# A change to a kernel

A Trainium2 kernel in raw Bass. Each change is traced through the code before it is run; then its result is given, and at the end why.

## The inputs

The reference program's inputs, by name, type and shape:

~~~text
x: float32 [10000, 512]
src: int32 [5000]
dst: int32 [5000]
edge_attr_512: float32 [5000, 512]
L0_gnn_eps: float32 []
L0_gnn_W1: float32 [512, 1024]
L0_gnn_b1: float32 [1024]
L0_gnn_g1: float32 [1024]
L0_gnn_be1: float32 [1024]
L0_gnn_W2: float32 [1024, 512]
L0_gnn_b2: float32 [512]
L0_gnn_g2: float32 [512]
L0_gnn_be2: float32 [512]
L1_gnn_W1: float32 [512, 512]
L1_gnn_b1: float32 [512]
L1_gnn_W2: float32 [512, 512]
L1_gnn_b2: float32 [512]
L2_gnn_path_coeffs: float32 [64]
L2_gnn_path_indices: int32 [64, 3]
L3_gnn_WO_w: float32 [512, 512]
L3_gnn_WO_b: float32 [512]
L3_gnn_WI_w: float32 [512, 512]
L3_gnn_WI_b: float32 [512]
L3_gnn_WS_w: float32 [512, 512]
L3_gnn_WS_b: float32 [512]
L3_gnn_mlp_w: float32 [512, 1024]
L3_gnn_mlp_b: float32 [512]
L3_gnn_prelu_a: float32 [1]
~~~

## The kernel

This version passes the check below. Parts that the changes do not touch are left out, as marked.

~~~python
from contextlib import ExitStack
import numpy as np
import concourse.bass as bass
import concourse.mybir as mybir
F32 = mybir.dt.float32
F32R = mybir.dt.float32r
BF16 = mybir.dt.bfloat16
I32 = mybir.dt.int32
ALU = mybir.AluOpType
ACT = mybir.ActivationFunctionType
DS = bass.ds
P = 128
N = 10000
E = 5000
D = 512
# ... lines 16 to 18 left out
GT = 4
GR = GT * P
NG = -(-N // GR)
TAIL = N - (NG - 1) * GR
# ... lines 23 to 33 left out
SEG, EXT, PATHS = 16, 32, 64
# ... lines 35 to 37 left out
def load_group(eng, dst, dram, g, tail, sem, width=D):
    if not tail:
        eng.dma_start(dst, dram[DS(g * GR, GR), 0:width].rearrange("(k p) d -> p k d", p=P)).then_inc(sem, 16)
        return
    full = TAIL // P
    eng.dma_start(dst[:, 0:full], dram[g * GR:g * GR + full * P, 0:width].rearrange("(k p) d -> p k d", p=P)).then_inc(sem, 16)
    eng.dma_start(dst[0:TAIL - full * P, full], dram[g * GR + full * P:N, 0:width]).then_inc(sem, 16)
def store_group(eng, dram, src, g, tail, sem):
    if not tail:
        eng.dma_start(dram[DS(g * GR, GR), :].rearrange("(k p) d -> p k d", p=P), src).then_inc(sem, 16)
        return
    full = TAIL // P
    eng.dma_start(dram[g * GR:g * GR + full * P, :].rearrange("(k p) d -> p k d", p=P), src[:, 0:full]).then_inc(sem, 16)
    eng.dma_start(dram[g * GR + full * P:N, :], src[0:TAIL - full * P, full]).then_inc(sem, 16)
# ... lines 52 to 56 left out
        for group, nxt in zip(four, four[1:] + [first_of_next]):
# ... lines 58 to 66 left out
    for group, nxt in zip(rest, rest[1:] + [None]):
# ... lines 68 to 81 left out
def wait_uses(eng, sem, value):
    if not isinstance(value, int) or value > 0:
        eng.wait_ge(sem, value)
# ... lines 85 to 92 left out
def make_tables(nc, ctx):
    t = Tables()
    def sb(name, shape, dt):
        return ctx.enter_context(nc.sbuf_tensor(name, shape, dt))
# ... lines 97 to 101 left out
    t.same = [sb(f"same{q}", [P, ET, P], BF16) for q in range(2)]
# ... lines 103 to 119 left out
    t.seg_in = dram("seg_a", [TROWS, D])
    t.seg_dst = dram("seg_b", [TROWS, D])
    t.seg_src = dram("seg_c", [TROWS, D])
    t.y1 = dram("y1", [NG, P, HC, GR])
    t.y2 = dram("y2", [NG, P, DC, GR])
# ... lines 125 to 128 left out
def sort_edges(nc, t, src, dst):
    keys = (dst, src)
    with ExitStack() as ctx:
        ctx.enter_context(nc.cleanup_on_exit())
        def sb(name, shape, dt=F32):
            return ctx.enter_context(nc.sbuf_tensor(name, shape, dt))
# ... lines 135 to 147 left out
        before = sb("before", [NB, NB])
# ... lines 149 to 165 left out
        psum = [ctx.enter_context(nc.psum_tensor(f"sort_ps{i}", [P, 512], F32)) for i in range(8)]
        def sem(name):
            return nc.alloc_semaphore(name)
# ... lines 169 to 171 left out
        with nc.Block() as block:
            @block.sync
            def _(sp):
# ... lines 175 to 181 left out
                for q, table in enumerate((t.seg_in, t.seg_dst, t.seg_src)):
# ... lines 183 to 225 left out
            def _(a):
                for q in range(2):
                    with a.Fori(0, ET // 8) as i:
                        for b in range(2):
                            a.wait_ge(counted, 10 * q + 2 * i + b + 1)
                            a.sem_inc(fenced, 1)
                            nc.scalar.copy(count[:, q, :, DS(8 * i + 4 * b, 4)], psum[2 + 2 * q + b][0:NB, :].rearrange("p (t n) -> p n t", n=P)).then_inc(evacuated, 1)
# ... lines 233 to 268 left out
        with nc.Block() as block:
            @block.vector
            def _(v):
# ... lines 272 to 293 left out
                link(nc.vector.tensor_tensor(total[:, :, 1:P], endf[:, :, 1:P], endf[:, :, 0:P - 1], ALU.subtract))
                link(nc.vector.tensor_tensor(total[:, :, 0], endf[:, :, 0], offset[:], ALU.subtract))
# ... lines 296 to 321 left out
                link(nc.vector.scalar_tensor_tensor(rank[:], upto[:], -1.0, tie[:], ALU.add, ALU.subtract))
# ... lines 323 to 382 left out
def index_edges(nc, t, q):
    with ExitStack() as ctx:
        ctx.enter_context(nc.cleanup_on_exit())
        def sb(name, shape, dt=F32):
            return ctx.enter_context(nc.sbuf_tensor(f"{name}{q}", shape, dt))
        def sem(name):
            return nc.alloc_semaphore(f"{name}{q}")
# ... lines 390 to 398 left out
        psum = [ctx.enter_context(nc.psum_tensor(f"index{q}_ps{i}", [P, 4, P], F32)) for i in range(3)]
        back, ends, cut_got, made = sem("back"), sem("ends"), sem("cut_got"), sem("imade")
        step, ended, diagd, spread, same_made = sem("istep"), sem("iended"), sem("diagd"), sem("spread"), sem("same_made")
        with nc.Block() as block:
# ... lines 403 to 417 left out
            def _(v):
# ... lines 419 to 425 left out
                for four in range(ET // 4 + 1):
# ... lines 427 to 431 left out
                    if four:
                        v.wait_ge(spread, four)
                        keys = keyf[:, 4 * four - 4:4 * four].rearrange("p (t o) -> p t o", o=1).to_broadcast([P, 4, P])
                        nc.vector.tensor_tensor(t.same[q][:, 4 * four - 4:4 * four, :], psum[(four - 1) % 2][:], keys, ALU.is_equal).then_inc(same_made, 1)
# ... lines 436 to 450 left out
                link(nc.vector.tensor_tensor(destf[:], rowf[:], spare[:], ALU.subtract))
# ... lines 452 to 481 left out
def make_norm(nc, ctx, name):
    norm = Tables()
    def sb(what, shape):
        return ctx.enter_context(nc.sbuf_tensor(f"{name}_{what}", shape, F32))
# ... lines 486 to 488 left out
    norm.measured, norm.pooling, norm.pooled, norm.rooted, norm.step, norm.ready = (
        nc.alloc_semaphore(f"{name}_{s}") for s in ("measured", "pooling", "pooled", "rooted", "step", "ready"))
# ... lines 491 to 521 left out
def make_completion(nc, ctx, q, table, name, psum=None):
# ... lines 523 to 526 left out
    c.psum = ctx.enter_context(nc.psum_tensor(f"{name}_cut_ps", [P, D], F32)) if psum is None else psum
# ... lines 528 to 548 left out
def split_weights(nc, v, parts, raw, loaded, halved):
    v.wait_ge(loaded, 16 * len(parts))
    for n, ((_, high, low), view) in enumerate(zip(parts, raw)):
        nc.vector.tensor_copy(high, view).then_inc(halved, 1)
        v.wait_ge(halved, n + 1)
        nc.vector.tensor_tensor(low, view, high.bitcast(F32), ALU.subtract)
def complete_and_load(nc, t, name, tables, parts):
    with ExitStack() as ctx:
# ... lines 557 to 559 left out
        loaded, halved = nc.alloc_semaphore(f"{name}_loaded"), nc.alloc_semaphore(f"{name}_halved")
        with nc.Block() as block:
# ... lines 562 to 575 left out
            def _(v):
                for c in completions:
                    add_ends(nc, v, c)
                if parts:
                    split_weights(nc, v, parts, [view[:] for view in raw], loaded, halved)
def sum_segments(nc, t, rows, table, name, normed, times=None):
    q = 0
    with ExitStack() as ctx:
        ctx.enter_context(nc.cleanup_on_exit())
        def sb(what, shape, dt=F32):
            return ctx.enter_context(nc.sbuf_tensor(f"{name}_{what}", shape, dt))
        def sem(what):
            return nc.alloc_semaphore(f"{name}_{what}")
# ... lines 589 to 591 left out
        high, low = sb("high", [P, 2, GT, D], F32R), sb("low", [P, 2, GT, D], F32R)
        same = sb("same", [P, 2, GT, P], F32R)
        out = sb("out", [P, 2, GT, D])
        psum = [ctx.enter_context(nc.psum_tensor(f"{name}_ps{i}", [P, D], F32)) for i in range(8)]
        norm = make_norm(nc, ctx, name + "n") if normed else None
        indexed, sent = sem("indexed"), sem("sent")
        gathered, stored = [sem(f"gathered{p}") for p in range(2)], [sem(f"stored{p}") for p in range(2)]
        relued, halved, split, widened, summed, copied = (sem(s) for s in ("relued", "halved", "split", "widened", "summed", "copied"))
        used = relued if normed else split
        with nc.Block() as block:
# ... lines 602 to 613 left out
            def _(v):
                v.sem_inc(halved, TILE_CREDIT)
                v.sem_inc(split, TILE_CREDIT)
# ... lines 617 to 623 left out
                def body(g, par, i, nxt):
# ... lines 625 to 628 left out
                    v.wait_ge(summed, tiles_two_before(g))
                    for k in range(GT):
                        if normed:
                            v.wait_ge(relued, tile_done(g, k))
                        nc.vector.tensor_copy(high[:, par, k, :], z[:, par, k, :]).then_inc(halved, 1)
                    for k in range(GT):
                        v.wait_ge(halved, tile_done(g, k))
                        nc.vector.tensor_tensor(low[:, par, k, :], z[:, par, k, :], high[:, par, k, :].bitcast(F32), ALU.subtract).then_inc(split, 1)
                edge_groups(v, coefficients, body)
            @block.scalar
            def _(a):
                a.sem_inc(copied, TILE_CREDIT)
                a.sem_inc(widened, GROUP_CREDIT)
# ... lines 642 to 644 left out
                def prepare(g, par, i):
                    a.wait_ge(summed, tiles_two_before(g))
                    nc.scalar.copy(same[:, par], t.same[q][:, DS(g * GT, GT), :]).then_inc(widened, 1)
                    if normed:
                        norm_root(nc, a, norm, t, g, par, GT)
                        a.wait_ge(norm.ready, group_done(g))
                        a.wait_ge(split, tiles_two_before(g))
# ... lines 652 to 654 left out
                def body(g, par, i, nxt):
                    if nxt:
                        prepare(*nxt)
                    wait_uses(a, stored[par], 16 * i)
                    for k in range(GT):
                        a.wait_ge(summed, tile_done(g, k))
                        nc.scalar.copy(out[:, par, k, :], psum[4 * par + k][:]).then_inc(copied, 1)
                edge_groups(a, prepare, body)
            @block.tensor
            def _(pe):
                pe.sem_inc(summed, TILE_CREDIT)
                def body(g, par, i, nxt):
                    pe.wait_ge(widened, group_done(g))
                    pe.wait_ge(copied, tiles_two_before(g))
                    for k in range(GT):
                        pe.wait_ge(split, tile_done(g, k))
                        nc.tensor.matmul(psum[4 * par + k][:], same[:, par, k, :], low[:, par, k, :], start=True, stop=False)
                        nc.tensor.matmul(psum[4 * par + k][:], same[:, par, k, :], high[:, par, k, :], start=False, stop=True).then_inc(summed, 1)
                edge_groups(pe, nothing, body)
            @block.sync
            def _(sp):
                def store(g, par, i, nxt):
                    sp.wait_ge(copied, tile_done(g, GT - 1))
                    sp.dma_start(table[DS(g * GR, GR), :].rearrange("(k p) d -> p k d", p=P), out[:, par]).then_inc(stored[par], 16)
                edge_groups(sp, nothing, store)
                for par in range(2):
                    sp.wait_ge(stored[par], 16 * (EG // 2))
# ... lines 682 to 684 left out
def gin_up(nc, t, x, eps, w1, b1, stats):
    with ExitStack() as ctx:
        ctx.enter_context(nc.cleanup_on_exit())
        def sb(what, shape, dt=F32):
            return ctx.enter_context(nc.sbuf_tensor(f"up_{what}", shape, dt))
        def sem(what):
            return nc.alloc_semaphore(f"up_{what}")
        wh, wl = sb("wh", [P, DC, H], F32R), sb("wl", [P, DC, H], F32R)
        complete_and_load(nc, t, "upw", [(0, t.seg_in)], [(w1.rearrange("(c p) n -> p c n", p=P), wh[:], wl[:])])
        bias, own = sb("bias", [P, 1, HC]), sb("own", [P, 1])
        xin, agg, h = sb("x", [P, 2, GT, D]), sb("agg", [P, 2, GT, D]), sb("h", [P, 2, GT, D])
        ah, al = sb("ah", [P, 2, DC, GR], F32R), sb("al", [P, 2, DC, GR], F32R)
        y = sb("y", [P, HC, GR])
        index = sb("index", [P, 2, GT], I32)
        turn_ps = [ctx.enter_context(nc.psum_tensor(f"up_tps{i}", [P, DC, P], F32)) for i in range(4)]
        y_ps = [ctx.enter_context(nc.psum_tensor(f"up_yps{i}", [P, GR], F32)) for i in range(4)]
# ... lines 701 to 703 left out
        stored = [sem(f"stored{p}") for p in range(2)]
        relued, combined, turned, halved, split = (sem(s) for s in ("relued", "combined", "turned", "halved", "split"))
        produced, biased, measured = sem("produced"), sem("biased"), sem("measured")
        HALF = HC // 2
        with nc.Block() as block:
# ... lines 709 to 717 left out
            def _(pl):
                def fetch(g, par, i, slot, lap, tail):
# ... lines 720 to 724 left out
                    for k in range(tiles):
                        nc.gpsimd.indirect_dma_start(out=agg[:, par, k, :], out_offset=None, in_=t.seg_in,
# ... lines 727 to 729 left out
            def _(v):
                v.sem_inc(combined, TILE_CREDIT)
                v.sem_inc(split, TILE_CREDIT)
# ... lines 733 to 746 left out
                def lows(g, par, tail):
                    for k in range(tiles_of(tail)):
                        v.wait_ge(halved, tile_done(g, k))
                        cols = slice(k * P, (k + 1) * P)
                        nc.vector.tensor_tensor(al[:, par, :, cols], turn_ps[k][:], ah[:, par, :, cols].bitcast(F32), ALU.subtract).then_inc(split, 1)
                def measure_y(g, tail, chunks):
                    for m in chunks:
                        v.wait_ge(biased, HC * g + m + 5)
                        nc.vector.bn_stats(stats[:, m, DS(g, 1), :].rearrange("p o s -> p (o s)"), y[:, m, 0:(TAIL if tail else GR)]).then_inc(measured, 1)
# ... lines 756 to 767 left out
            def _(a):
                norm_credit_scalar(a, norm)
                a.sem_inc(relued, TILE_CREDIT)
                a.sem_inc(halved, TILE_CREDIT)
# ... lines 772 to 780 left out
                def highs(g, par, tail):
                    a.wait_ge(produced, HC * g + 4)
                    for k in range(tiles_of(tail)):
                        a.wait_ge(turned, tile_done(g, k))
                        nc.scalar.copy(ah[:, par, :, k * P:(k + 1) * P], turn_ps[k][:]).then_inc(halved, 1)
                def finish(g, i, tail, half):
                    cols = TAIL if tail else GR
                    wait_uses(a, stored[half], 16 * g)
# ... lines 789 to 793 left out
                    a.dma_start(t.y1[DS(g, 1), :, half * HALF:(half + 1) * HALF, 0:cols].rearrange("o p c n -> p (o c) n"),
                                y[:, half * HALF:(half + 1) * HALF, 0:cols]).then_inc(stored[half], 16)
# ... lines 796 to 806 left out
                for half in range(2):
                    a.wait_ge(stored[half], 16 * NG)
            @block.tensor
            def _(pe):
                pe.sem_inc(turned, TILE_CREDIT)
                pe.sem_inc(produced, HC + 4)
                def turn(g, par, i, slot, lap, tail):
                    for k in range(tiles_of(tail)):
                        pe.wait_ge(combined, tile_done(g, k))
                        pe.wait_ge(split, tile_before(g, k))
# ... lines 817 to 819 left out
                def product(g, par, tail, chunks):
                    cols = TAIL if tail else GR
# ... lines 822 to 827 left out
                def body(g, par, i, slot, lap, tail, nxt):
                    pe.wait_ge(split, tile_done(g, tiles_of(tail) - 1))
# ... lines 830 to 834 left out
def batch_norm_coefficients(nc, t, stats, gamma, beta, coef, chunks, name, parts=()):
    with ExitStack() as ctx:
        ctx.enter_context(nc.cleanup_on_exit())
        def sb(what, shape):
            return ctx.enter_context(nc.sbuf_tensor(f"{name}_{what}", shape, F32))
        def sem(what):
            return nc.alloc_semaphore(f"{name}_{what}")
# ... lines 842 to 846 left out
        with nc.Block() as block:
# ... lines 848 to 857 left out
            def _(v):
# ... lines 859 to 871 left out
                link(nc.vector.tensor_tensor(coef[:, 1, :], gb[:, 1, :], half[:], ALU.subtract))
                if parts:
                    split_weights(nc, v, parts, [view[:] for view in raw], w_loaded, w_halved)
def gin_down(nc, t, up_stats, g1, be1, w2, b2, coef, stats):
    with ExitStack() as ctx:
        ctx.enter_context(nc.cleanup_on_exit())
        def sb(what, shape, dt=F32):
            return ctx.enter_context(nc.sbuf_tensor(f"down_{what}", shape, dt))
        def sem(what):
            return nc.alloc_semaphore(f"down_{what}")
# ... lines 882 to 884 left out
        z = sb("z", [P, 2, HC, GR])
        zh, zl = sb("zh", [P, HC, GR], F32R), sb("zl", [P, HC, GR], F32R)
        y = sb("y", [P, 2, DC, GR])
        psum = [ctx.enter_context(nc.psum_tensor(f"down_ps{i}", [P, GR], F32)) for i in range(8)]
        consts, placed, fetched, listed = sem("consts"), sem("placed"), sem("fetched"), sem("listed")
        loaded, stored = [sem(f"loaded{p}") for p in range(2)], [sem(f"stored{p}") for p in range(2)]
        relued, halved, split, used = sem("relued"), sem("halved"), sem("split"), sem("used")
        produced, biased, measured = sem("produced"), sem("biased"), sem("measured")
        with nc.Block() as block:
            @block.sync
            def _(sp):
                column_loads(sp, bias[:], [b2], consts)
                def load(g, par, i, slot, lap, tail):
                    cols = TAIL if tail else GR
                    sp.wait_ge(split, HC * g + HC)
# ... lines 900 to 906 left out
            def _(a):
# ... lines 908 to 910 left out
                def apply(g, par, i, slot, lap, tail):
                    cols = TAIL if tail else GR
# ... lines 913 to 916 left out
                def body(g, par, i, slot, lap, tail, nxt):
                    cols = TAIL if tail else GR
                    if nxt:
                        apply(*nxt)
                    wait_uses(a, stored[par], 16 * i)
# ... lines 922 to 926 left out
                    a.dma_start(t.y2[DS(g, 1), :, :, 0:cols].rearrange("o p c n -> p (o c) n"), y[:, par, :, 0:cols]).then_inc(stored[par], 16)
                node_groups(a, apply, body)
                for par in range(2):
                    a.wait_ge(stored[par], 16 * (NG // 2))
            @block.vector
            def _(v):
                v.sem_inc(halved, HC)
                v.sem_inc(split, 2 * HC)
                v.sem_inc(measured, TILE_CREDIT)
                def halve(g, par, i, slot, lap, tail):
                    cols = TAIL if tail else GR
                    for m in range(HC):
# ... lines 939 to 943 left out
                        nc.vector.tensor_copy(zh[:, m, 0:cols], z[:, par, m, 0:cols]).then_inc(halved, 1)
# ... lines 945 to 947 left out
                def lower(g, par, m, cols):
                    v.wait_ge(halved, HC * g + m + HC + 1)
                    nc.vector.tensor_tensor(zl[:, m, 0:cols], z[:, par, m, 0:cols], zh[:, m, 0:cols].bitcast(F32), ALU.subtract).then_inc(split, 1)
                def body(g, par, i, slot, lap, tail, nxt):
                    if nxt:
                        halve(*nxt)
                    for m in range(DC):
                        v.wait_ge(biased, tile_done(g, m))
                        nc.vector.bn_stats(stats[:, m, DS(g, 1), :].rearrange("p o s -> p (o s)"), y[:, par, m, 0:(TAIL if tail else GR)]).then_inc(measured, 1)
                node_groups(v, halve, body)
            @block.tensor
            def _(pe):
                pe.sem_inc(used, HC - 1)
                pe.sem_inc(produced, TILE_CREDIT)
                def body(g, par, i, slot, lap, tail, nxt):
                    cols = TAIL if tail else GR
                    pe.wait_ge(biased, tiles_two_before(g))
                    for c in range(HC):
                        pe.wait_ge(split, HC * g + c + 2 * HC + 1)
# ... lines 967 to 974 left out
def gin_out(nc, t, x, coef):
    with ExitStack() as ctx:
        ctx.enter_context(nc.cleanup_on_exit())
        def sb(what, shape, dt=F32):
            return ctx.enter_context(nc.sbuf_tensor(f"out_{what}", shape, dt))
        def sem(what):
            return nc.alloc_semaphore(f"out_{what}")
        xin, h, u = sb("x", [P, 4, GT, D]), sb("h", [P, 2, GT, D]), sb("u", [P, 4, DC, GR])
        out = sb("out", [P, 2, GT, D])
        psum = [ctx.enter_context(nc.psum_tensor(f"out_ps{i}", [P, DC, P], F32)) for i in range(8)]
        norm = make_norm(nc, ctx, "outn")
        loaded, stored = [sem(f"loaded{s}") for s in range(4)], [sem(f"stored{p}") for p in range(2)]
# ... lines 987 to 989 left out
        with nc.Block() as block:
            @block.sync
            def _(sp):
                def load(g, par, i, slot, lap, tail):
                    cols = TAIL if tail else GR
# ... lines 995 to 1003 left out
            def _(a):
# ... lines 1005 to 1007 left out
                def apply(g, par, i, slot, lap, tail):
                    cols = TAIL if tail else GR
# ... lines 1010 to 1019 left out
                def body(g, par, i, slot, lap, tail, nxt):
# ... lines 1021 to 1023 left out
                    store_group(a, t.x1, out[:, par], g, tail, stored[par])
                node_groups(a, apply, body)
                a.wait_ge(stored[0], 16 * (NG // 2))
                a.wait_ge(stored[1], 16 * (NG // 2 + 1))
# ... lines 1028 to 1039 left out
            def _(v):
# ... lines 1041 to 1047 left out
                def body(g, par, i, slot, lap, tail, nxt):
# ... lines 1049 to 1051 left out
                    wait_uses(v, stored[par], 16 * i)
# ... lines 1053 to 1062 left out
def gcn(nc, t, layer, rows, w, b, out_rows, residual=None):
    normed = layer == 0
    name = f"gcn{layer}"
    with ExitStack() as ctx:
        ctx.enter_context(nc.cleanup_on_exit())
        def sb(what, shape, dt=F32):
            return ctx.enter_context(nc.sbuf_tensor(f"{name}_{what}", shape, dt))
        def sem(what):
            return nc.alloc_semaphore(f"{name}_{what}")
        wh, wl = sb("wh", [P, DC, D], F32R), sb("wl", [P, DC, D], F32R)
        complete_and_load(nc, t, name + "w", [(0, t.seg_in)], [(w.rearrange("(c p) n -> p c n", p=P), wh[:], wl[:])])
# ... lines 1074 to 1080 left out
        turn_ps = [ctx.enter_context(nc.psum_tensor(f"{name}_tps{i}", [P, DC, P], F32)) for i in range(4)]
        row_ps = [ctx.enter_context(nc.psum_tensor(f"{name}_rps{i}", [P, D], F32)) for i in range(4)]
# ... lines 1083 to 1085 left out
        res_loaded, stored = [sem(f"res_loaded{p}") for p in range(2)], [sem(f"stored{p}") for p in range(2)]
        relued, combined, turned, halved, split = (sem(n) for n in ("relued", "combined", "turned", "halved", "split"))
        produced, scaled, finished = sem("produced"), sem("scaled"), sem("finished")
        used = relued if normed else combined
        with nc.Block() as block:
# ... lines 1091 to 1101 left out
            def _(pl):
                def fetch(g, par, i, slot, lap, tail):
# ... lines 1104 to 1108 left out
                    for k in range(tiles):
                        nc.gpsimd.indirect_dma_start(out=agg[:, par, k, :], out_offset=None, in_=t.seg_in,
# ... lines 1111 to 1113 left out
            def _(v):
                v.sem_inc(combined, TILE_CREDIT)
                v.sem_inc(split, TILE_CREDIT)
# ... lines 1117 to 1133 left out
                def lower(g, par, i, slot, lap, tail):
                    for k in range(tiles_of(tail)):
                        v.wait_ge(halved, tile_done(g, k))
                        nc.vector.tensor_tensor(al[:, par, k], turn_ps[k][:], ah[:, par, k].bitcast(F32), ALU.subtract).then_inc(split, 1)
# ... lines 1138 to 1140 left out
                def body(g, par, i, slot, lap, tail, nxt):
                    if nxt:
                        combine(*nxt)
                    if not normed:
                        wait_uses(v, stored[par], 16 * i)
# ... lines 1146 to 1158 left out
            def _(a):
                a.sem_inc(halved, TILE_CREDIT)
                if normed:
                    a.sem_inc(relued, TILE_CREDIT)
                    a.sem_inc(finished, TILE_CREDIT)
                    norm_credit_scalar(a, norm)
                def apply(g, par, i, slot, lap, tail):
                    if normed:
                        norm_root(nc, a, norm, t, g, par, tiles_of(tail))
                        a.wait_ge(norm.ready, group_done(g))
                        a.wait_ge(combined, tiles_two_before(g))
                        for k in range(tiles_of(tail)):
                            nc.scalar.activation(s[:, par, k, :], xin[:, slot, k, :], ACT.Relu, bias=norm.shift[:, par, k:k + 1],
                                                 scale=norm.scale[:, par, k:k + 1]).then_inc(relued, 1)
                def higher(g, par, i, slot, lap, tail):
                    a.wait_ge(produced, tiles_two_before(g))
                    for k in range(tiles_of(tail)):
                        a.wait_ge(turned, tile_done(g, k))
                        nc.scalar.copy(ah[:, par, k], turn_ps[k][:]).then_inc(halved, 1)
                def start(g, par, i, slot, lap, tail):
                    apply(g, par, i, slot, lap, tail)
                    higher(g, par, i, slot, lap, tail)
# ... lines 1181 to 1193 stand in the diff
                a.wait_ge(stored[0], 16 * (NG // 2))
                a.wait_ge(stored[1], 16 * (NG // 2 + 1))
            @block.tensor
            def _(pe):
                pe.sem_inc(turned, TILE_CREDIT)
                pe.sem_inc(produced, TILE_CREDIT)
                def turn(g, par, i, slot, lap, tail):
                    for k in range(tiles_of(tail)):
                        pe.wait_ge(combined, tile_done(g, k))
                        pe.wait_ge(split, tile_before(g, k))
                        for c in range(DC):
                            mm = nc.tensor.transpose(turn_ps[k][:, c, :], agg[:, par, k, c * P:(c + 1) * P], t.ident[:])
                        mm.then_inc(turned, 1)
                def body(g, par, i, slot, lap, tail, nxt):
                    for k in range(tiles_of(tail)):
                        pe.wait_ge(split, tile_done(g, k))
                        pe.wait_ge(scaled, tile_before(g, k))
                        for c in range(DC):
                            mm = product3(nc, row_ps[k][:], ah[:, par, k, c, :], al[:, par, k, c, :], wh[:, c, :], wl[:, c, :], c == 0, c == DC - 1)
                        mm.then_inc(produced, 1)
                    if nxt:
                        turn(*nxt)
                node_groups(pe, turn, body)
BT = ET // 2
TERMS = 8
BG = BT // GT
def path_products(nc, t, rows, edge_attr, paths, coeffs):
    with ExitStack() as ctx:
        ctx.enter_context(nc.cleanup_on_exit())
        def sb(what, shape, dt=F32):
            return ctx.enter_context(nc.sbuf_tensor(f"path_{what}", shape, dt))
        def sem(what):
# ... lines 1226 to 1242 stand in the diff
            def _(sp):
                sp.dma_start(coef[:], coeffs.rearrange("(o d) -> o d", o=1).to_broadcast([P, PATHS])).then_inc(consts, 16)
# ... lines 1245 to 1251 stand in the diff
                for batch in range(2):
                    if batch:
                        pl.wait_ge(accumulated, PATHS + TERMS)
                    for k in range(BT):
                        col = batch * BT + k
                        nc.gpsimd.indirect_dma_start(out=h[:, k, :], out_offset=None, in_=rows,
                                                     in_offset=bass.IndirectOffsetOnAxis(ap=t.other[0][:, col:col + 1], axis=0)).then_inc(gathered[k // GT], 16)
                    for k in range(BT):
                        col = batch * BT + k
                        nc.gpsimd.indirect_dma_start(out=attr[:, k, :], out_offset=None, in_=edge_attr,
                                                     in_offset=bass.IndirectOffsetOnAxis(ap=t.eid[0][:, col:col + 1], axis=0)).then_inc(attr_got, 16)
            @block.vector
            def _(v):
                norm_credit_vector(v, norm)
                v.sem_inc(accumulated, TERMS)
                v.wait_ge(consts, 32)
                nc.vector.tensor_scalar(code_f[:, 0], ids[:, :, 2], float(SEG), None, ALU.mult).then_inc(coded_step, 1)
                v.wait_ge(coded_step, 1)
                nc.vector.tensor_tensor(code_f[:, 1], code_f[:, 0], ids[:, :, 1], ALU.add).then_inc(coded_step, 1)
                v.wait_ge(coded_step, 2)
                nc.vector.tensor_scalar(code_f[:, 0], code_f[:, 1], float(SEG), None, ALU.mult).then_inc(coded_step, 1)
                v.wait_ge(coded_step, 3)
                nc.vector.tensor_tensor(code_f[:, 1], code_f[:, 0], ids[:, :, 0], ALU.add).then_inc(coded_step, 1)
                v.wait_ge(coded_step, 4)
                pairs = code_f[:, 1].rearrange("o (a two) -> o a two", two=2)
                nc.vector.tensor_scalar(code_f[:, 0, 0:PATHS // 2], pairs[:, :, 1], float(SEG ** 3), None, ALU.mult).then_inc(coded_step, 1)
                v.wait_ge(coded_step, 5)
                nc.vector.tensor_tensor(code[:], code_f[:, 0, 0:PATHS // 2], pairs[:, :, 0], ALU.add).then_inc(coded_step, 1)
                v.wait_ge(coded_step, 6)
# ... lines 1281 to 1287 stand in the diff
                        v.wait_ge(gathered[b], GT * 16 * (batch + 1))
                        norm_statistics(nc, v, norm, h[:, b * GT:(b + 1) * GT], g, g % 2, GT)
                        norm_coefficients(nc, v, norm, g, g % 2, GT)
                    v.wait_ge(relued, BT * (batch + 1))
                    v.wait_ge(attr_got, BT * 16 * (batch + 1))
                    v.wait_ge(cleared, batch + 1)
                    with v.Fori(0, PATHS // TERMS) as i:
                        path = TERMS * i
                        done = PATHS * batch + path
                        third = []
                        def multiply(j):
                            if j % 2 == 0:
                                word.append(v.value_load(code[0:1, DS(i * (TERMS // 2) + j // 2, 1)], min_val=0, max_val=SEG ** 6 - 1))
                            own = word[-1] % SEG ** 3 if j % 2 == 0 else word[-1] // SEG ** 3
                            first, second = own % SEG, (own // SEG) % SEG
                            third.append(own // SEG ** 2)
                            v.wait_ge(accumulated, done + j + 1)
                            nc.vector.scalar_tensor_tensor(term[:, j], hv[:, :, DS(first, 1), :].rearrange("p t o k -> p t (o k)"), coef[:, DS(path + j, 1)],
                                                           av[:, :, DS(second, 1), :].rearrange("p t o k -> p t (o k)"), ALU.mult, ALU.mult).then_inc(multiplied, 1)
                        word = []
                        multiply(0)
                        for j in range(TERMS):
                            if j + 1 < TERMS:
                                multiply(j + 1)
                            v.wait_ge(multiplied, done + j + 1)
# ... lines 1313 to 1324 stand in the diff
                for batch in range(2):
                    for b in range(BG):
                        g = batch * BG + b
                        norm_root(nc, a, norm, t, g, g % 2, GT)
                        a.wait_ge(norm.ready, group_done(g))
                        for k in range(GT):
                            n = b * GT + k
                            nc.scalar.activation(h[:, n, :], h[:, n, :], ACT.Relu, bias=norm.shift[:, g % 2, k:k + 1],
                                                 scale=norm.scale[:, g % 2, k:k + 1]).then_inc(relued, 1)
# ... lines 1334 to 1360 stand in the diff
        def sb(what, shape, dt=F32):
            return ctx.enter_context(nc.sbuf_tensor(f"fold_{what}", shape, dt))
        def sem(what):
            return nc.alloc_semaphore(f"fold_{what}")
        mlp, mlp_t = sb("mlp", [P, DC, 2 * D]), sb("mlp_t", [P, 2 * DC, D])
        w = sb("w", [P, 3, DC, D])
        bcol, bsum, wide = sb("bcol", [P, 3, DC]), sb("bsum", [P, 2, DC]), sb("wide", [P, 2 * DC, P])
        brow = sb("brow", [1, D])
        psum = [ctx.enter_context(nc.psum_tensor(f"fold_ps{i}", [P, D], F32)) for i in range(8)]
        loaded, turned, copied, produced, halved, split = (sem(s) for s in ("loaded", "turned", "copied", "produced", "halved", "split"))
        completion = make_completion(nc, ctx, 0, t.seg_in, "fold", psum[7])
        step, constant, summed = sem("step"), sem("constant"), sem("summed")
        order = [(n, c) for n in range(3) for c in range(DC)]
        with nc.Block() as block:
            @block.sync
            def _(sp):
                load_ends(sp, completion)
                sp.dma_start(mlp[:], mlp_w.rearrange("(c p) n -> p c n", p=P)).then_inc(loaded, 16)
                for n, x in enumerate((ws_w, wo_w, wi_w)):
                    sp.dma_start(w[:, n], x.rearrange("(c p) n -> p c n", p=P)).then_inc(loaded, 16)
# ... lines 1381 to 1386 left out
            def _(pe):
# ... lines 1388 to 1394 left out
                pe.wait_ge(copied, 2 * DC)
                for i, (n, c) in enumerate(order):
                    if i >= 4:
                        pe.wait_ge(split, i - 3)
# ... lines 1399 to 1406 left out
            def _(a):
                for j in range(2 * DC):
                    a.wait_ge(turned, j + 1)
                    nc.scalar.copy(mlp_t[:, j, :], psum[j][:]).then_inc(copied, 1)
                for i, (n, c) in enumerate(order):
                    a.wait_ge(produced, i + 1)
                    nc.scalar.copy(folded[n][0][:, c, :], psum[i % 4][:]).then_inc(halved, 1)
            @block.vector
            def _(v):
# ... lines 1416 to 1421 left out
                for i, (n, c) in enumerate(order):
                    v.wait_ge(halved, i + 1)
                    nc.vector.tensor_tensor(folded[n][1][:, c, :], psum[i % 4][:], folded[n][0][:, c, :].bitcast(F32), ALU.subtract).then_inc(split, 1)
                v.wait_ge(constant, 1)
                const_high, const_low = const_halves
                nc.vector.tensor_tensor(brow[:], psum[7][0:1, :], brow[:], ALU.add).then_inc(summed, 1)
                v.wait_ge(summed, 1)
                nc.vector.tensor_copy(const_high[:], brow[:]).then_inc(summed, 1)
                v.wait_ge(summed, 2)
                nc.vector.tensor_tensor(const_low[:], brow[:], const_high[:].bitcast(F32), ALU.subtract)
def sum_messages(nc, t, q, rows, edge_attr, weight, table, name):
    with ExitStack() as ctx:
        ctx.enter_context(nc.cleanup_on_exit())
        def sb(what, shape, dt=F32):
            return ctx.enter_context(nc.sbuf_tensor(f"{name}_{what}", shape, dt))
        def sem(what):
            return nc.alloc_semaphore(f"{name}_{what}")
        index = sb("index", [P, 2, GT, 3], I32)
        x, z, attr = sb("x", [P, 2, GT, D]), sb("z", [P, 2, GT, D]), sb("attr", [P, 2, GT, D])
        high, low = sb("high", [P, GT, D], F32R), sb("low", [P, GT, D], F32R)
        same = sb("same", [P, 2, GT, P], F32R)
        ah, al = sb("ah", [P, GT, DC, P], F32R), sb("al", [P, GT, DC, P], F32R)
        out = sb("out", [P, 2, GT, D])
        turn_ps = [ctx.enter_context(nc.psum_tensor(f"{name}_tps{i}", [P, DC, P], F32)) for i in range(4)]
        row_ps = [ctx.enter_context(nc.psum_tensor(f"{name}_rps{i}", [P, D], F32)) for i in range(4)]
# ... lines 1447 to 1450 left out
        stored = [sem(f"stored{p}") for p in range(2)]
        x_added = [sem(f"x_added{p}") for p in range(2)]
        relued, formed, halved, split = (sem(s) for s in ("relued", "formed", "halved", "split"))
        widened, summed, t_halved, t_split, produced, copied = (sem(s) for s in ("widened", "summed", "t_halved", "t_split", "produced", "copied"))
        with nc.Block() as block:
            @block.gpsimd
            def _(pl):
                def fetch(g, par, i):
# ... lines 1459 to 1470 left out
                    gather(x, t.seg_in, 1, x_added, compute_op=ALU.add)
                edge_groups(pl, fetch, lambda g, par, i, nxt: nxt and fetch(*nxt))
            @block.vector
            def _(v):
                norm_credit_vector(v, norm)
                for s in (formed, split, t_split):
# ... lines 1477 to 1481 left out
                def body(g, par, i, nxt):
                    v.wait_ge(attr_got[par], 64 * (i + 1))
                    for k in range(GT):
                        v.wait_ge(relued, tile_done(g, k))
                        nc.vector.tensor_tensor(z[:, par, k, :], z[:, par, k, :], attr[:, par, k, :], ALU.subtract).then_inc(formed, 1)
                    for k in range(GT):
                        v.wait_ge(halved, tile_done(g, k))
                        nc.vector.tensor_tensor(low[:, k, :], z[:, par, k, :], high[:, k, :].bitcast(F32), ALU.subtract).then_inc(split, 1)
                    if nxt:
                        coefficients(*nxt)
                    for k in range(GT):
                        v.wait_ge(t_halved, tile_done(g, k))
                        nc.vector.tensor_tensor(al[:, k], turn_ps[k][:], ah[:, k].bitcast(F32), ALU.subtract).then_inc(t_split, 1)
                edge_groups(v, coefficients, body)
            @block.scalar
            def _(a):
                norm_credit_scalar(a, norm)
                for s in (relued, halved, t_halved, copied):
                    a.sem_inc(s, TILE_CREDIT)
                a.sem_inc(widened, GROUP_CREDIT)
                def root(g, par, i):
                    a.wait_ge(summed, tiles_two_before(g))
                    nc.scalar.copy(same[:, par], t.same[q][:, DS(g * GT, GT), :]).then_inc(widened, 1)
                    norm_root(nc, a, norm, t, g, par, GT)
                def apply(g, par, i):
                    a.wait_ge(norm.ready, group_done(g))
                    a.wait_ge(split, tiles_two_before(g))
# ... lines 1509 to 1511 left out
                def give(g, par, i, k):
                    if k == 0:
                        wait_uses(a, stored[par], 16 * i)
                    a.wait_ge(produced, tile_done(g, k))
                    a.sem_inc(fenced, 1)
                    nc.scalar.activation(out[:, par, k, :], row_ps[k][:], ACT.Identity, scale=t.share[q][:, DS(g * GT + k, 1)]).then_inc(copied, 1)
# ... lines 1518 to 1520 left out
                def body(g, par, i, nxt):
                    for k in range(GT):
                        a.wait_ge(formed, tile_done(g, k))
                        a.wait_ge(summed, tile_before(g, k))
                        nc.scalar.copy(high[:, k, :], z[:, par, k, :]).then_inc(halved, 1)
# ... lines 1526 to 1528 left out
                    for k in range(GT):
                        a.wait_ge(summed, tile_done(g, k))
                        a.wait_ge(produced, tile_before(g, k))
                        nc.scalar.copy(ah[:, k], turn_ps[k][:]).then_inc(t_halved, 1)
# ... lines 1533 to 1539 left out
            def _(pe):
                pe.sem_inc(summed, TILE_CREDIT)
                pe.sem_inc(produced, TILE_CREDIT)
                def total(g, par, i):
                    pe.wait_ge(widened, group_done(g))
                    for k in range(GT):
                        pe.wait_ge(split, tile_done(g, k))
                        pe.wait_ge(t_split, tile_before(g, k))
                        for c in range(DC):
                            nc.tensor.matmul(turn_ps[k][:, c, :], low[:, k, c * P:(c + 1) * P], same[:, par, k, :], start=True, stop=False)
                            mm = nc.tensor.matmul(turn_ps[k][:, c, :], high[:, k, c * P:(c + 1) * P], same[:, par, k, :], start=False, stop=True)
                        mm.then_inc(summed, 1)
                def body(g, par, i, nxt):
                    for k in range(GT):
                        pe.wait_ge(t_split, tile_done(g, k))
                        pe.wait_ge(copied, tile_before(g, k))
# ... lines 1556 to 1562 left out
            def _(sp):
                def store(g, par, i, nxt):
                    sp.wait_ge(copied, tile_done(g, GT - 1))
                    sp.dma_start(table[DS(g * GR, GR), :].rearrange("(k p) d -> p k d", p=P), out[:, par]).then_inc(stored[par], 16)
                edge_groups(sp, nothing, store)
                for par in range(2):
                    sp.wait_ge(stored[par], 16 * (EG // 2))
def last_layer(nc, t, rows, weight, const_halves, slope, out_rows):
    name = "last"
    with ExitStack() as ctx:
        ctx.enter_context(nc.cleanup_on_exit())
        def sb(what, shape, dt=F32):
            return ctx.enter_context(nc.sbuf_tensor(f"{name}_{what}", shape, dt))
        def sem(what):
            return nc.alloc_semaphore(f"{name}_{what}")
# ... lines 1578 to 1585 left out
        turn_ps = [ctx.enter_context(nc.psum_tensor(f"{name}_tps{i}", [P, DC, P], F32)) for i in range(4)]
        row_ps = [ctx.enter_context(nc.psum_tensor(f"{name}_rps{i}", [P, D], F32)) for i in range(4)]
# ... lines 1588 to 1591 left out
        stored = sem("stored")
        relued, turned, halved, split = (sem(n) for n in ("relued", "turned", "halved", "split"))
        produced, z_ready, negated, bent, finished = (sem(n) for n in ("produced", "z_ready", "negated", "bent", "finished"))
        with nc.Block() as block:
# ... lines 1596 to 1603 left out
            def _(pl):
                def add_segments(g, par, i, slot, lap, tail):
# ... lines 1606 to 1612 left out
                    for k in range(tiles):
                        nc.gpsimd.indirect_dma_start(out=x[:, slot, k, :], out_offset=None, in_=t.seg_in, compute_op=ALU.add,
# ... lines 1615 to 1639 left out
            def _(v):
                norm_credit_vector(v, norm)
                for s in (split, z_ready, bent, finished):
# ... lines 1643 to 1650 left out
                def lower(g, par, i, slot, lap, tail):
                    for k in range(tiles_of(tail)):
                        v.wait_ge(halved, tile_done(g, k))
                        nc.vector.tensor_tensor(al[:, par, k], turn_ps[k][:], ah[:, par, k].bitcast(F32), ALU.subtract).then_inc(split, 1)
# ... lines 1655 to 1657 left out
                def body(g, par, i, slot, lap, tail, nxt):
# ... lines 1659 to 1670 left out
                    wait_uses(v, stored, 16 * g)
# ... lines 1672 to 1676 left out
            def _(a):
                norm_credit_scalar(a, norm)
                for s in (relued, halved, negated):
                    a.sem_inc(s, TILE_CREDIT)
                nc.scalar.copy(one[:], t.ones[0:1, :]).then_inc(one_ready, 1)
# ... lines 1682 to 1688 left out
                def higher(g, par, i, slot, lap, tail):
                    a.wait_ge(produced, tiles_two_before(g))
                    for k in range(tiles_of(tail)):
                        a.wait_ge(turned, tile_done(g, k))
                        nc.scalar.copy(ah[:, par, k], turn_ps[k][:]).then_inc(halved, 1)
                def start(*group):
                    apply(*group)
                    higher(*group)
                def body(g, par, i, slot, lap, tail, nxt):
                    if nxt:
                        apply(*nxt)
                    if nxt:
                        higher(*nxt)
# ... lines 1702 to 1706 left out
                    store_group(a, out_rows, out[:], g, tail, stored)
                node_groups(a, start, body)
                a.wait_ge(stored, 16 * (NG + 1))
            @block.tensor
            def _(pe):
# ... lines 1712 to 1714 left out
                def turn(g, par, i, slot, lap, tail):
                    for k in range(tiles_of(tail)):
                        pe.wait_ge(relued, tile_done(g, k))
                        pe.wait_ge(split, tile_before(g, k))
# ... lines 1719 to 1721 left out
                def body(g, par, i, slot, lap, tail, nxt):
                    for k in range(tiles_of(tail)):
                        pe.wait_ge(split, tile_done(g, k))
# ... lines 1725 to 1733 left out
def gnn_program(nc, x, src, dst, edge_attr, l0_eps, l0_w1, l0_b1, l0_g1, l0_be1, l0_w2, l0_b2, l0_g2, l0_be2,
                l1_w1, l1_b1, l1_w2, l1_b2, coeffs, paths, wo_w, wo_b, wi_w, wi_b, ws_w, ws_b, mlp_w, mlp_b, slope, out):
    with ExitStack() as ctx:
# ... lines 1737 to 1739 left out
        sum_segments(nc, t, x, t.seg_in, "ginseg", True)
# ... lines 1741 to 1750 left out
        sum_segments(nc, t, t.x1, t.seg_in, "gcnseg0", True, t.dis_other)
        gcn(nc, t, 0, t.x1, l1_w1, l1_b1, t.r1)
        sum_segments(nc, t, t.r1, t.seg_in, "gcnseg1", False)
# ... lines 1754 to 1782 left out
~~~

## The check

Each version is built for the chip and then run in the instruction-level simulator with its race detector on. The run must end, and the outputs must be finite and agree with the reference within bounds. A version can fail by a data race, a semaphore race, a deadlock, NaN or inf, wrong values, a read of memory that it has not written, or a refusal by the build. The simulator fills memory that was never written with NaN and refuses most reads of bytes that still belong to an earlier tile.

## Change 1, to the kernel above

~~~diff
--- before.py
+++ after.py
@@ -1181,13 +1181,13 @@
                 def body(g, par, i, slot, lap, tail, nxt):
                     if nxt:
                         apply(*nxt)
+                    if nxt:
+                        higher(*nxt)
                     if normed:
                         wait_uses(a, stored[par], 16 * i)
                         for k in range(tiles_of(tail)):
                             a.wait_ge(scaled, tile_done(g, k))
                             nc.scalar.activation(out[:, par, k, :], tmp[:, k, :], ACT.Relu, scale=t.dis[:, DS(g * GT + k, 1)]).then_inc(finished, 1)
-                    if nxt:
-                        higher(*nxt)
                     a.wait_ge(finished, tile_done(g, tiles_of(tail) - 1))
                     store_group(a, out_rows, out[:, par], g, tail, stored[par])
                 node_groups(a, start, body)
@@ -1226,17 +1226,16 @@
             return nc.alloc_semaphore(f"path_{what}")
         h, attr, o = sb("h", [P, BT, D]), sb("attr", [P, BT, D]), sb("o", [P, BT, D])
         term = sb("term", [P, TERMS, BT, EXT])
-        high, low = sb("high", [P, GT, D], F32R), sb("low", [P, GT, D], F32R)
-        same = sb("same", [P, GT, P], F32R)
-        out = sb("out", [P, GT, D])
+        same = sb("same", [P, 2, GT, P])
+        out = sb("out", [P, 2, GT, D])
         coef, ids, code = sb("coef", [P, PATHS]), sb("ids", [1, PATHS, 3], I32), sb("code", [1, PATHS // 2], I32)
         code_f = sb("code_f", [1, 2, PATHS])
-        psum = [ctx.enter_context(nc.psum_tensor(f"path_ps{i}", [P, D], F32)) for i in range(4)]
+        psum = [ctx.enter_context(nc.psum_tensor(f"path_ps{i}", [P, D], F32)) for i in range(8)]
         norm = make_norm(nc, ctx, "pathn")
         consts, coded, coded_step = sem("consts"), sem("coded"), sem("coded_step")
         gathered, attr_got, stored = [sem(f"gathered{b}") for b in range(BG)], sem("attr_got"), sem("stored")
         relued, cleared, multiplied, accumulated = sem("relued"), sem("cleared"), sem("multiplied"), sem("accumulated")
-        halved, split, widened, summed, copied = (sem(s) for s in ("halved", "split", "widened", "summed", "copied"))
+        widened, summed, copied = sem("widened"), sem("summed"), sem("copied")
         ALL = 2 * BG
         with nc.Block() as block:
             @block.sync
@@ -1245,7 +1244,9 @@
                 sp.dma_start(ids[:].rearrange("o a b -> o (a b)"), paths.rearrange("(o a) b -> o (a b)", o=1)).then_inc(consts, 16)
                 for g in range(ALL):
                     sp.wait_ge(copied, GT * (g + 1))
-                    sp.dma_start(t.seg_in[g * GR:(g + 1) * GR, :].rearrange("(k p) d -> p k d", p=P), out[:]).then_inc(stored, 16)
+                    if g:
+                        sp.wait_ge(stored, 16 * g)
+                    sp.dma_start(t.seg_in[g * GR:(g + 1) * GR, :].rearrange("(k p) d -> p k d", p=P), out[:, g % 2]).then_inc(stored, 16)
                 sp.wait_ge(stored, 16 * ALL)
             @block.gpsimd
             def _(pl):
@@ -1281,7 +1282,7 @@
                 hv, av, ov = (x[:].rearrange("p t (s k) -> p t s k", k=EXT) for x in (h, attr, o))
                 for batch in range(2):
                     if batch:
-                        v.wait_ge(split, BT)
+                        v.wait_ge(summed, BT)
                     nc.vector.memset(o[:], 0.0).then_inc(cleared, 1)
                     for b in range(BG):
                         g = batch * BG + b
@@ -1313,12 +1314,6 @@
                             v.wait_ge(accumulated, done + j + TERMS)
                             there = ov[:, :, DS(third[j], 1), :].rearrange("p t o k -> p t (o k)")
                             nc.vector.tensor_tensor(there, there, term[:, j], ALU.add).then_inc(accumulated, 1)
-                    for b in range(BG):
-                        g = batch * BG + b
-                        for k in range(GT):
-                            n = GT * g + k + 1
-                            v.wait_ge(halved, n)
-                            nc.vector.tensor_tensor(low[:, k, :], o[:, b * GT + k, :], high[:, k, :].bitcast(F32), ALU.subtract).then_inc(split, 1)
             @block.scalar
             def _(a):
                 norm_credit_scalar(a, norm)
@@ -1334,27 +1329,24 @@
                     a.wait_ge(accumulated, PATHS * (batch + 1) + TERMS)
                     for b in range(BG):
                         g = batch * BG + b
-                        if g:
-                            a.wait_ge(summed, GT * g)
-                        nc.scalar.copy(same[:], t.same[0][:, g * GT:(g + 1) * GT, :]).then_inc(widened, 1)
-                        for k in range(GT):
-                            nc.scalar.copy(high[:, k, :], o[:, b * GT + k, :]).then_inc(halved, 1)
-                        if g:
-                            wait_uses(a, stored, 16 * g)
+                        if g >= 2:
+                            a.wait_ge(summed, GT * (g - 1))
+                        nc.scalar.copy(same[:, g % 2], t.same[0][:, g * GT:(g + 1) * GT, :]).then_inc(widened, 1)
+                        if g >= 2:
+                            a.wait_ge(stored, 16 * (g - 1))
                         for k in range(GT):
                             a.wait_ge(summed, GT * g + k + 1)
-                            nc.scalar.copy(out[:, k, :], psum[k][:]).then_inc(copied, 1)
+                            nc.scalar.copy(out[:, g % 2, k, :], psum[4 * (g % 2) + k][:]).then_inc(copied, 1)
             @block.tensor
             def _(pe):
                 for g in range(ALL):
+                    if g % BG == 0:
+                        pe.wait_ge(accumulated, PATHS * (g // BG + 1) + TERMS)
                     pe.wait_ge(widened, g + 1)
                     for k in range(GT):
-                        n = GT * g + k + 1
-                        pe.wait_ge(split, n)
-                        if g:
-                            pe.wait_ge(copied, n - GT)
-                        nc.tensor.matmul(psum[k][:], same[:, k, :], low[:, k, :], start=True, stop=False)
-                        nc.tensor.matmul(psum[k][:], same[:, k, :], high[:, k, :], start=False, stop=True).then_inc(summed, 1)
+                        if g >= 2:
+                            pe.wait_ge(copied, GT * (g - 2) + k + 1)
+                        nc.tensor.matmul(psum[4 * (g % 2) + k][:], same[:, g % 2, k, :], o[:, (g % BG) * GT + k, :], start=True, stop=True).then_inc(summed, 1)
 def fold_weights(nc, t, wo_w, wi_w, ws_w, mlp_w, wo_b, wi_b, ws_b, mlp_b, folded, const_halves):
     with ExitStack() as ctx:
         ctx.enter_context(nc.cleanup_on_exit())
~~~

### Trace

1. Hunks in order.
 - Hunk 1, `gcn` scalar `body`: `higher(*nxt)` moves ahead of the normed Relu block. It touches `ah`, `turn_ps`, `halved`, `produced`, `turned`, `scaled` and `finished`.
 - Hunk 2, `path_products` allocation: `high` and `low` go, `same` and `out` get two slots, `same` becomes F32, `psum` goes from 4 to 8, and `halved` and `split` go.
 - Hunk 3, sync: the store waits on `stored` and reads `out[:, g % 2]`.
 - Hunk 4, vector: the batch-1 wait becomes `summed` at `BT`.
 - Hunk 5, vector: the `low` subtraction loop goes.
 - Hunk 6, scalar: slots by `g % 2`, and the waits apply from `g >= 2`.
 - Hunk 6, tensor: one F32 matmul per tile reading `o`, with waits on `accumulated` and `copied`.

2. Hunk 1: can the scalar queue now block itself? Before Relu(g) it waits in `higher(g+1)` for `produced` at `tiles_two_before(g+1)`, the tiles of g-1, and for `turned` of g+1. PE issues `turn(g+1)` after all products of g. Those wait on `split` of g and `scaled` at `tile_before(g, k)`, which is tile k of g-1. `turn(g+1)` also needs `combined` of g+1, whose Relu input comes from `apply(g+1)`, still ahead of `higher`.

 First trip, g=0: `higher(0)` ran in `start`, so `halved` of group 0 is out and the vector can form `split` of 0. PE multiplies group 0 on credits and turns group 1. Nothing there needs Relu(0).

 Middle trip, g=5: PE needs `scaled` of group 4. The vector's write of `tmp[:, k, :]` for group 4 must follow the Relu that read group 3. That Relu sits in scalar body 3, already past. Scaling of group 5 needs Relu of group 4, in body 4, also past. So both a vector order with scaling before `lower(g+1)` and the reverse order advance.

 Last trip: `nxt` is None and both calls are skipped. The vector lines 1146 to 1158 are left out, so the exact `finished` wait is not visible. With a single-buffered `tmp`, a wait on the previous group's Relu is satisfied as described.

3. Hunk 1 hazards: does the earlier `higher` overwrite live data? `ah[:, par]` for g+1 was last used by products of g-1. The `a.wait_ge(produced, tiles_two_before(g))` inside `higher` covers that read, and `lower` of g-1 precedes those products through `split`. `turn_ps[k]` is read only after `turned`. The unnormed layer has no Relu block here; its order relative to the `finished` wait is unchanged. The move is safe.

4. Hunk 2 space: per partition the old `high` 8 KiB, `low` 8, `same` 2 and `out` 8 make 26 KiB. The new `same` 4 and `out` 16 make 20 KiB. SBUF use falls. PSUM holds 8 tiles of 512 fp32 = 2 KiB, exactly 8 banks. `sum_segments` allocates eight alongside `make_norm` too, so the norm takes none when normed. The uses of `psum`, `out` and `same` all carry the new index. No remaining line of `path_products` names `high`, `low`, `halved` or `split`.

5. Hunk 6 operands: is an F32 by F32 matmul legal? `same` is `[P, 2, GT, P]` F32, so the stationary slice is 128 by 128. `o[:, n, :]` is 128 by 512 F32. Output is 512 fp32 in one bank, within the limit the Trainium skill gives (a moving operand up to 128×512 for all dtypes, one bank per output). Both operands are F32, so no F32R producer rule arises. `start=True, stop=True` makes each a complete group, and no two groups share a bank while open. The result is the 0/1 matrix times fp32 `o`, which replaces the high plus low sum, so the value is unchanged to fp32 precision.

6. Does PE read `o` only after the vector finished? E=5000 needs 40 tiles, so ET=40, BT=20, BG=5, ALL=10. `accumulated` gets a credit of 8 and one increment per path, 64 per batch. PE waits at g=0 for 64·1+8 = 72 and at g=5 for 64·2+8 = 136. All 64 adds of that batch are needed for those totals, and each increment rides on its add. Groups 1 to 4 follow on the same queue. The index `(g % BG) * GT + k` gives 0 at g=0, 19 at g=4, k=3, then 0 at g=5. That matches `o` for each batch.

7. Hunk 4: does batch 1's memset wait for every reader of `o`? The only reader outside the vector is now PE; the scalar copy into `high` is gone. `v.wait_ge(summed, BT)` asks for 20, and batch 0 issues 5·4 = 20 matmuls, each incrementing once. The 21st matmul needs `accumulated` at 136, which comes after the memset, so 20 means exactly batch 0. Closed.

8. Hunk 6, `same`: at g=2 slot 0 is rewritten after `summed` ≥ 4, meaning group 0 has been multiplied. At g=5 slot 1 waits for 16, covering group 3. At g=9 it waits for 32, covering group 7. PE reads after `widened` ≥ g+1, and the scalar queue issues one widening per group. Correct.

9. PSUM reuse: group g, tile k uses bank 4·(g%2)+k. At g=2, k=0 PE waits `copied` ≥ 1, group 0's tile 0. At g=9, k=3 it waits 4·7+4 = 32, group 7's last copy. The scalar reads a bank only after `summed` ≥ 4g+k+1. PE may meanwhile write the group's later tiles, each in its own bank, so the collision that the Trainium skill describes for one bank and quadrant does not arise.

10. `out` and `stored`: could a later store's partial increments satisfy an earlier wait, as the Trainium skill warns for DMAs sharing a semaphore? Sync waits `stored` ≥ 16·g before issuing store g, so one store is in flight. At g=2 the scalar waits 16, so store 0 has landed before slot 0 is rewritten. At g=9 it waits 128, so store 7 has landed. The store waits `copied` ≥ 4(g+1), all four tiles. The final wait is 160. The added wait is what keeps this single semaphore sound.

11. Does the path loop deadlock? At g the scalar's `same` copy needs group g-2 done, PE then runs, the scalar copies, and sync stores. Store g depends only on store g-1 and copies of g. Across the batch boundary, PE group 4 needs `copied` up to 12 and `widened` 5. Both come from scalar batch 0, which needs `accumulated` 72 only. Vector batch 1 then starts, PE waits for 136, and the scalar does Relu before its own wait for 136. No cycle appears. The removed vector loop's waits on `halved` vanish with their producer.

12. Weighing: every added read has a closing wait. The riskiest is PE's direct read of `o` against batch 1's memset and adds, closed by `pe.wait_ge(accumulated, PATHS * (g // BG + 1) + TERMS)` and `v.wait_ge(summed, BT)`. The remaining doubt is the unseen vector code in `gcn`. The forecast is a pass.

Verdict before the run: it passes the check (chance of passing: 90 in 100).

### Result

The version passed the check.

## Why change 1 passed

A near version failed with a semaphore race:

~~~text
SemaphoreRace: SP (I-18554) increments semaphore 115:path_stored from 16 to 32 and is not ordered after Activation (I-19937)'s wait for it >= 16, which can be met by SP (I-18552) (incremented it to 16) and also by this update: on hardware the wait may pass after either.
~~~

From that version to this one:

~~~diff
--- before.py
+++ after.py
@@ -1245,4 +1245,6 @@
                 for g in range(ALL):
                     sp.wait_ge(copied, GT * (g + 1))
+                    if g:
+                        sp.wait_ge(stored, 16 * g)
                     sp.dma_start(t.seg_in[g * GR:(g + 1) * GR, :].rearrange("(k p) d -> p k d", p=P), out[:, g % 2]).then_inc(stored, 16)
                 sp.wait_ge(stored, 16 * ALL)
~~~

The easiest place to break was the single `stored` semaphore in `path_products`. Before the change, `wait_uses(a, stored, 16 * g)` stood ahead of the copies of group g, and store g waits for those copies, so store g could not start until store g-1 had landed.

With two `out` slots the scalar engine waits only from `g >= 2`, for `16 * (g - 1)`, so its waits no longer keep stores apart. Group 1 has no such wait, and store 1 could start while store 0 is in flight.

The near version lacked `if g: sp.wait_ge(stored, 16 * g)`. Its message says that an SP increment of `path_stored` from 16 to 32 is not ordered after the Activation wait for 16, which either update can meet. The message names the semaphore and the two engines; by the counts the updates are stores 0 and 1, and the only Activation wait for 16 is the one at g=2 guarding the rewrite of slot 0.

With the line present, store 1 is issued only after 16 is reached, so only store 0 can supply the first 16. The same holds up to g=9, whose scalar wait is 128 and whose store waits for 144.

The deciding rule is the Trainium skill's: two DMAs in flight on one semaphore let a wait pass before the earlier one has fully landed. The message applies it.

The trace in hindsight. Step 10 decided it: it asked whether a later store's increments could meet an earlier wait, and closed that on SP's wait for `16 * g`. Its scalar waits of 16 at g=2 and 128 at g=9, and SP's final wait of 160, all recount correctly.

Step 2 rested partly on left-out vector code in `gcn`; the pass settles that the moved `higher` neither deadlocks nor races in the simulator. Step 4 inferred from `sum_segments` that `make_norm` takes no PSUM; the build agrees. Step 6 took ET as 40, whose definition is left out. The credit helpers' definitions are left out too. Behaviour on a chip is not run.

To carry over. When a store's output buffer goes from one slot to two but its stores keep one completion semaphore, check that each store is issued only after the previous one's full count, or after every wait that does not count it, because the wait of the engine that refills the slots, moved one group back, no longer enforces either.
